# Two-part fp16 message split with range-derived power-of-two scaling, one-hot widening moved to ScalarE, and a reordered VectorE edge loop

A Trainium2 kernel in raw Bass, reviewed for correctness before it was run.

## The reference

~~~python
import numpy as np
import jax
import jax.numpy as jnp
def _softmax(x, axis=-1):
    return jax.nn.softmax(x, axis=axis)
def _gelu(x):
    return jax.nn.gelu(x, approximate=True)
def _silu(x):
    return jax.nn.silu(x)
def _sigmoid(x):
    return jax.nn.sigmoid(x)
def _layernorm(x, axis=-1, eps=1e-05):
    m = jnp.mean(x, axis=axis, keepdims=True)
    v = jnp.var(x, axis=axis, keepdims=True)
    return (x - m) / jnp.sqrt(v + eps)
def _scatter_add(tgt, idx, src, axis=0):
    return tgt.at[idx].add(src)
def _segment_sum(src, seg, n):
    return jax.ops.segment_sum(src, seg, n)
kernel_name = 'mk_gnn_preln_d2_gnn_r8_cfbc55'
def setup_inputs(seed: int=0):
    np.random.seed(seed)
    _w = jnp.asarray
    def _rec_inputs():
        import jax
        import jax.numpy as jnp
        _gk = jax.random.key(seed)
        x = -0.0009044 + 1 * jax.random.normal(jax.random.fold_in(_gk, 1), (12500, 16), jnp.float32)
        src = jax.random.randint(jax.random.fold_in(_gk, 2), (400000,), 0, 12500, jnp.int32)
        dst = jax.random.randint(jax.random.fold_in(_gk, 3), (400000,), 0, 12500, jnp.int32)
        _o = jnp.argsort(dst, stable=True)
        src = src[_o]
        dst = dst[_o]
        edge_attr_16 = 2.32446e-05 + 1 * jax.random.normal(jax.random.fold_in(_gk, 12), (400000, 16), jnp.float32)
        edge_attr_2 = 0.000411684 + 0.577418 * jax.random.normal(jax.random.fold_in(_gk, 13), (400000, 2), jnp.float32)
        return (x, src, dst, edge_attr_16, edge_attr_2)
    x, src, dst, edge_attr_16, edge_attr_2 = _rec_inputs()
    def _L0_gnn_setup():
        import jax, jax.numpy as jnp
        import numpy as np
        N_NODES = 12500
        N_EDGES = 200000
        F_IN = 16
        F_OUT = 16
        N_BASIS = 4
        def linear_basis(u, n):
            centers = jnp.linspace(-1.0, 1.0, n, dtype=u.dtype)
            dx = 2.0 / (n - 1)
            return jnp.maximum(0.0, 1.0 - jnp.abs(u[:, None] - centers[None, :]) / dx)
        key = jax.random.key(seed)
        k1, k2, k3, k4, k5 = jax.random.split(key, 5)
        x = jax.random.normal(k1, (N_NODES, F_IN), dtype=jnp.float32)
        edge_index = jax.random.randint(k2, (2, N_EDGES), 0, N_NODES, dtype=jnp.int64)
        edge_attr = jax.random.uniform(k3, (N_EDGES, 2), dtype=jnp.float32, minval=-1.0, maxval=1.0)
        weight = jax.random.uniform(k4, (N_BASIS, N_BASIS, F_IN, F_OUT), dtype=jnp.float32, minval=-0.05, maxval=0.05)
        return {'x': x, 'edge_index': edge_index, 'edge_attr': edge_attr, 'weight': weight}
    _L0_gnn_all = _L0_gnn_setup()
    _L0_gnn_in = {k: v for k, v in _L0_gnn_all.items() if k in ('weight',)}
    del _L0_gnn_all
    def _L1_gnn_setup():
        import jax, jax.numpy as jnp
        import numpy as np
        N_NODES = 6250
        N_EDGES = 62500
        IN_F = 16
        OUT_F = 16
        E_DIM = 16
        key = jax.random.key(seed)
        k1, k2, k3, k4, k5 = jax.random.split(key, 5)
        feat = jax.random.normal(k1, (N_NODES, IN_F), dtype=jnp.float32)
        efeat = jax.random.normal(k2, (N_EDGES, E_DIM), dtype=jnp.float32)
        W_e = jax.random.normal(k3, (E_DIM, IN_F * OUT_F), dtype=jnp.float32) * (1.0 / np.sqrt(E_DIM))
        b_e = jnp.zeros((IN_F * OUT_F,), dtype=jnp.float32)
        bias = jnp.zeros((OUT_F,), dtype=jnp.float32)
        src = jax.random.randint(k4, (N_EDGES,), 0, N_NODES, dtype=jnp.int32)
        dst = jax.random.randint(k5, (N_EDGES,), 0, N_NODES, dtype=jnp.int32)
        return {'feat': feat, 'efeat': efeat, 'W_e': W_e, 'b_e': b_e, 'bias': bias, 'src': src, 'dst': dst}
    _L1_gnn_all = _L1_gnn_setup()
    _L1_gnn_in = {k: v for k, v in _L1_gnn_all.items() if k in ('W_e', 'b_e', 'bias')}
    del _L1_gnn_all
    return {'x': x, 'src': src, 'dst': dst, 'edge_attr_16': edge_attr_16, 'edge_attr_2': edge_attr_2, 'L0_gnn_weight': _L0_gnn_in['weight'], 'L1_gnn_W_e': _L1_gnn_in['W_e'], 'L1_gnn_b_e': _L1_gnn_in['b_e'], 'L1_gnn_bias': _L1_gnn_in['bias']}
def reference(x, src, dst, edge_attr_16, edge_attr_2, L0_gnn_weight, L1_gnn_W_e, L1_gnn_b_e, L1_gnn_bias):
    import jax
    import jax.numpy as jnp
    def _L0_gnn_ref(x, edge_index, edge_attr, weight):
        import jax, jax.numpy as jnp
        import numpy as np
        N_NODES = 12500
        N_EDGES = 200000
        F_IN = 16
        F_OUT = 16
        N_BASIS = 4
        def linear_basis(u, n):
            centers = jnp.linspace(-1.0, 1.0, n, dtype=u.dtype)
            dx = 2.0 / (n - 1)
            return jnp.maximum(0.0, 1.0 - jnp.abs(u[:, None] - centers[None, :]) / dx)
        row, col = (edge_index[0], edge_index[1])
        x_j = x[col]
        bx = linear_basis(edge_attr[:, 0], N_BASIS)
        by = linear_basis(edge_attr[:, 1], N_BASIS)
        t = (bx[:, :, None] * by[:, None, :]).reshape(-1, N_BASIS * N_BASIS)
        w_flat = weight.reshape(N_BASIS * N_BASIS, F_IN, F_OUT)
        msg = jnp.zeros((x_j.shape[0], F_OUT), dtype=x.dtype)
        for k in range(N_BASIS * N_BASIS):
            msg = msg + t[:, k, None] * (x_j @ w_flat[k])
        out = jax.ops.segment_sum(msg, row, num_segments=N_NODES)
        return out
    def _L1_gnn_ref(feat, efeat, W_e, b_e, bias, src, dst):
        import jax, jax.numpy as jnp
        import numpy as np
        N_NODES = 6250
        N_EDGES = 62500
        IN_F = 16
        OUT_F = 16
        E_DIM = 16
        E = efeat.shape[0]
        N, in_f = feat.shape
        out_f = bias.shape[0]
        ew = (efeat @ W_e + b_e).reshape(E, in_f, out_f)
        msg = jnp.einsum('ei,eio->eo', feat[src], ew)
        summed = jax.ops.segment_sum(msg, dst, num_segments=N)
        cnt = jax.ops.segment_sum(jnp.ones((E,), feat.dtype), dst, num_segments=N)
        neigh = summed / jnp.maximum(cnt, 1.0)[:, None]
        return neigh + bias
    edge_index = jnp.stack([src, dst])
    h = jnp.maximum(_layernorm(x, axis=-1), 0.0)
    x = x + _L0_gnn_ref(h, edge_index, edge_attr_2, L0_gnn_weight)
    h = jnp.maximum(_layernorm(x, axis=-1), 0.0)
    x = x + _L1_gnn_ref(h, edge_attr_16, L1_gnn_W_e, L1_gnn_b_e, L1_gnn_bias, src, dst)
    return x
_drawn_inputs = setup_inputs
def setup_inputs(seed=0):
    import zlib
    import numpy as np
    out = dict(_drawn_inputs(seed))
    spreads = {'L1_gnn_b_e': (0.0, 0.1), 'L1_gnn_bias': (0.0, 0.1)}
    factors = {}
    for name, (base, spread) in spreads.items():
        noise = np.random.default_rng([zlib.crc32(name.encode()), seed]).standard_normal(out[name].shape)
        drawn = base * np.exp(spread * noise) if base else spread * noise
        out[name] = jnp.asarray(drawn.astype(out[name].dtype))
    for name, factor in factors.items():
        out[name] = (out[name] * factor).astype(out[name].dtype)
    return out
~~~

## The kernel before

This version passed the check below.

~~~python
from contextlib import ExitStack
import concourse.bass as bass
import numpy as np
from concourse import mybir
P = 128
N_NODES, N_EDGES, F = 12500, 400000, 16
LO = P // F
BLOCKS = -(-N_NODES // (P * LO))
PADDED = BLOCKS * P * LO
WHOLE = N_NODES // (P * LO)
TAIL_P = (N_NODES - WHOLE * P * LO) // LO
TAIL_LO = N_NODES - WHOLE * P * LO - TAIL_P * LO
HI = -(-N_NODES // LO)
BANKS = 4
HC = -(-HI // BANKS)
TILES = N_EDGES // P
GT = 5
SLOTS = 5
TURN = GT * SLOTS
TURNS = TILES // TURN
K = 16
NB = 4
PARTS = 3
KF = K * F
ROW = [KF, KF + F]
EPS = 1e-5
PQ = BLOCKS * LO
FREE = 1
def build(nc, x_in, src_in, dst_in, ea16_in, ea2_in, w0_in, we_in, be_in, bias_in, out):
    fp32, bf16, fp16, i32 = mybir.dt.float32, mybir.dt.bfloat16, mybir.dt.float16, mybir.dt.int32
    ALU, ACT, AX = mybir.AluOpType, mybir.ActivationFunctionType, mybir.AxisListType
    ds = bass.ds
    ctx = ExitStack()
    with ctx:
        def sb(name, shape, dt):
            return ctx.enter_context(nc.sbuf_tensor(name, shape, dt))
        def pb(name, shape, dt):
            return ctx.enter_context(nc.psum_tensor(name, shape, dt))
        def sem(name):
            return ctx.enter_context(nc.semaphore(name))
        table = [nc.dram_tensor(f"table{l}", (PADDED, ROW[l]), fp32, kind="Internal").ap() for l in (0, 1)]
        xs = sb("xs", [P, BLOCKS, P], fp32)
        hs = sb("hs", [P, BLOCKS, P], fp32)
        sq = sb("sq", [P, BLOCKS, P], fp32)
        stat = sb("stat", [P, 3, PQ], fp32)
        ends = [sb("dst_ids", [P, TILES], i32), sb("src_ids", [P, TILES], i32)]
        ea2 = sb("ea2", [P, TILES * 2], fp32)
        ident = sb("ident", [P, P], fp32)
        iota_hi = sb("iota_hi", [P, BANKS * HC], fp16)
        iota_lo = sb("iota_lo", [P, LO], fp32)
        iota_p = sb("iota_p", [P, P], fp32)
        iota_q = iota_p[:, 0:PQ]
        iota_row = sb("iota_row", [P, P], fp32)
        centers = sb("centers", [P, NB], fp32)
        zero = sb("zero", [P, HC], bf16)
        one = sb("one", [P, 1], fp32)
        bias_rows = sb("bias_rows", [P, F], fp32)
        w_nat = sb("w_nat", [F, 2, K, F], fp32)
        w_row = sb("w_row", [F, 2, ROW[1]], fp32)
        w_bd = [sb(f"w_bd{l}", [P, LO, ROW[l]], fp32) for l in (0, 1)]
        h_blk = sb("h_blk", [P, P], fp32)
        hT = sb("hT", [P, P], fp32)
        g_out = sb("g_out", [P, LO * ROW[1]], fp32)
        ids = sb("ids", [P, SLOTS, GT], i32)
        g = sb("g", [P, SLOTS, GT, ROW[1]], fp32)
        coef1 = sb("coef1", [P, SLOTS, GT, K], fp32)
        hats = sb("hats", [P, TURN, 2, NB], fp32)
        coef0 = sb("coef0", [P, TURN, K], fp32)
        prod = sb("prod", [P, GT, F, K], fp32)
        msg = sb("msg", [P, 2, GT, F], fp32)
        part = sb("part", [P, PARTS, GT, F], bf16)
        tgt_i = sb("tgt_i", [P, 4, TURN], i32)
        hi_f = sb("hi_f", [P, TURN], fp32)
        lo_f = sb("lo_f", [P, TURN], fp32)
        pq_f = sb("pq_f", [P, 2, TURN], fp32)
        oh_lo = sb("oh_lo", [P, TURN, LO], bf16)
        lhs = sb("lhs", [P, SLOTS, PARTS, GT, P], bf16)
        oh_hi = sb("oh_hi", [P, GT, BANKS, HC], bf16)
        sq_pq = sb("sq_pq", [P, GT, P + PQ], bf16)
        oh_pq = sb("oh_pq", [P, GT, P + PQ], bf16)
        acc_sb = sq[:, :, :].rearrange("p b c -> p (b c)")
        acc = pb("acc", [P, BANKS, 512], fp32)
        cnt = pb("cnt", [P, 512], fp32)
        ps_t = pb("ps_t", [P, 512], fp32)
        ps_g = pb("ps_g", [P, 2, 512], fp32)
        loads = sem("loads")
        w_loads, w_rows, bd_zero, bd_here = sem("w_loads"), sem("w_rows"), sem("bd_zero"), sem("bd_here")
        iota_made, ident_made, consts_made, tail_zero = (
            sem("iota_made"), sem("ident_made"), sem("consts_made"), sem("tail_zero"))
        dve_step = sem("dve_step")
        pool_step = sem("pool_step")
        act_step = sem("act_step")
        var_ready, sd_ready = sem("var_ready"), sem("sd_ready")
        h_ready = [sem(f"h_ready{l}") for l in (0, 1)]
        blk_ready = [sem(f"blk_ready{l}") for l in (0, 1)]
        blk_turned = [sem(f"blk_turned{l}") for l in (0, 1)]
        hT_ready = [sem(f"hT_ready{l}") for l in (0, 1)]
        g_made = [sem(f"g_made{l}") for l in (0, 1)]
        g_copied = [[sem(f"g_copied{l}_{b}") for b in (0, 1)] for l in (0, 1)]
        table_stored = [sem(f"table_stored{l}") for l in (0, 1)]
        ids_ready = [sem(f"ids_ready{l}") for l in (0, 1)]
        ids_settled = sem("ids_settled")
        rows_here = [[sem(f"rows_here{l}_{s}") for s in range(SLOTS)] for l in (0, 1)]
        rows_used = [[sem(f"rows_used{l}_{s}") for s in range(SLOTS)] for l in (0, 1)]
        coef_here = [sem(f"coef_here_{s}") for s in range(SLOTS)]
        pq_ready, pq_used = sem("pq_ready"), sem("pq_used")
        lhs_ready = [sem(f"lhs_ready{l}") for l in (0, 1)]
        hi_ready = [sem(f"hi_ready{l}") for l in (0, 1)]
        cnt_ready = sem("cnt_ready")
        tile_done = [[sem(f"tile_done{l}_{j}") for j in range(GT)] for l in (0, 1)]
        acc_done = [sem(f"acc_done{l}") for l in (0, 1)]
        acc_copied = [sem(f"acc_copied{l}") for l in (0, 1)]
        sums_turned = [sem(f"sums_turned{l}") for l in (0, 1)]
        sums_added = [sem(f"sums_added{l}") for l in (0, 1)]
        x_final, stored = sem("x_final"), sem("stored")
        N_LOADS = 7
        block = ctx.enter_context(nc.Block())
        @block.sync
        def _(sp):
            top = WHOLE * P * LO
            sp.wait_ge(tail_zero, 1)
            sp.dma_start(xs[:, 0:WHOLE, :], x_in[0:top, :].rearrange("(c p l) f -> p c (l f)", p=P, l=LO)).then_inc(loads, 16)
            sp.dma_start(xs[0:TAIL_P, WHOLE, :], x_in[top:top + TAIL_P * LO, :].rearrange("(p l) f -> p (l f)", l=LO)).then_inc(loads, 16)
            sp.dma_start(xs[TAIL_P:TAIL_P + 1, WHOLE, 0:TAIL_LO * F],
                         x_in[top + TAIL_P * LO:N_NODES, :].rearrange("(p l) f -> p (l f)", l=TAIL_LO)).then_inc(loads, 16)
            sp.dma_start(w_nat[:, 0, :, :], w0_in.rearrange("u v i o -> i (u v) o")).then_inc(w_loads, 16)
            sp.dma_start(w_nat[:, 1, :, :], we_in.rearrange("d (i o) -> i d o", o=F)).then_inc(w_loads, 16)
            sp.dma_start(w_row[:, 1, KF:KF + F], be_in.rearrange("(i o) -> i o", o=F)).then_inc(w_loads, 16)
            sp.dma_start(ends[0][:, :], dst_in.rearrange("(p t) -> p t", p=P)).then_inc(loads, 16)
            sp.dma_start(ends[1][:, :], src_in.rearrange("(p t) -> p t", p=P)).then_inc(loads, 16)
            sp.dma_start(ea2[:, :], ea2_in.rearrange("(p t) c -> p (t c)", p=P)).then_inc(loads, 16)
            sp.dma_start(bias_rows[:, :], bias_in.rearrange("(a o) -> a o", a=1).to_broadcast([P, F])).then_inc(loads, 16)
            sp.wait_ge(w_rows, 1)
            sp.wait_ge(bd_zero, 1)
            for l in (0, 1):
                for lo in range(LO):
                    sp.dma_start(w_bd[l][F * lo:F * lo + F, lo, :], w_row[:, l, 0:ROW[l]]).then_inc(bd_here, 16)
            for l in (0, 1):
                rows = table[l].rearrange("(c p l) r -> c p (l r)", p=P, l=LO)
                with sp.Fori(0, BLOCKS) as c:
                    for b in (0, 1):
                        sp.wait_ge(g_copied[l][b], (c + 1) * (LO // 2) + FREE)
                    sp.dma_start(rows[ds(c, 1), :, :].rearrange("a p r -> (a p) r"),
                                 g_out[:, 0:LO * ROW[l]]).then_inc(table_stored[l], 16)
                if l == 1:
                    ea = ea16_in.rearrange("(p t) d -> p (t d)", p=P)
                    with sp.Fori(0, TURNS) as i:
                        for s in range(SLOTS):
                            sp.wait_ge(rows_used[1][s], FREE + i)
                            sp.dma_start(coef1[:, s, :, :].rearrange("p t d -> p (t d)"),
                                         ea[:, ds(i * (TURN * K) + s * GT * K, GT * K)]).then_inc(coef_here[s], 16)
            sp.wait_ge(x_final, 1)
            sp.dma_start(out[0:top, :].rearrange("(c p l) f -> p c (l f)", p=P, l=LO), hs[:, 0:WHOLE, :]).then_inc(stored, 16)
            sp.dma_start(out[top:top + TAIL_P * LO, :].rearrange("(p l) f -> p (l f)", l=LO), hs[0:TAIL_P, WHOLE, :]).then_inc(stored, 16)
            sp.dma_start(out[top + TAIL_P * LO:N_NODES, :].rearrange("(p l) f -> p (l f)", l=TAIL_LO),
                         hs[TAIL_P:TAIL_P + 1, WHOLE, 0:TAIL_LO * F]).then_inc(stored, 16)
            sp.wait_ge(stored, 3 * 16)
        @block.gpsimd
        def _(pool):
            nc.gpsimd.iota(iota_p[:, :], [[1, P]], base=0, channel_multiplier=0, allow_small_or_imprecise_dtypes=True).then_inc(iota_made, 1)
            nc.gpsimd.iota(iota_row[:, :], [[0, P]], base=0, channel_multiplier=1, allow_small_or_imprecise_dtypes=True).then_inc(iota_made, 1)
            nc.gpsimd.iota(iota_lo[:, :], [[1, LO]], base=0, channel_multiplier=0, allow_small_or_imprecise_dtypes=True).then_inc(iota_made, 1)
            nc.gpsimd.iota(iota_hi[:, :], [[1, BANKS * HC]], base=0, channel_multiplier=0, allow_small_or_imprecise_dtypes=True).then_inc(iota_made, 1)
            pool.wait_ge(loads, 16 * N_LOADS)
            for l in (0, 1):
                pool.wait_ge(table_stored[l], 16 * (FREE + BLOCKS))
                with pool.Fori(0, TURNS) as i:
                    for s in range(SLOTS):
                        pool.wait_ge(rows_used[l][s], FREE + i)
                        nc.gpsimd.tensor_copy(ids[:, s, :], ends[l][:, ds(i * TURN + s * GT, GT)]).then_inc(ids_ready[l], 1)
                        pool.wait_ge(ids_ready[l], i * SLOTS + s + 1)
                        pool.sem_inc(ids_settled, 1)
                        for j in range(GT):
                            nc.gpsimd.indirect_dma_start(
                                out=g[:, s, j, 0:ROW[l]], out_offset=None, in_=table[l],
                                in_offset=bass.IndirectOffsetOnAxis(ap=ids[:, s, j:j + 1], axis=0),
                            ).then_inc(rows_here[l][s], 16)
        @block.scalar
        def _(act):
            for l in (0, 1):
                act.sem_inc(table_stored[l], 16 * FREE)
                act.sem_inc(hT_ready[l], FREE)
                for b in (0, 1):
                    act.sem_inc(g_copied[l][b], FREE)
                act.wait_ge(var_ready, l + 1)
                nc.scalar.activation(stat[:, 2, :], stat[:, 1, :], ACT.Sqrt).then_inc(sd_ready, 1)
                with act.Fori(0, BLOCKS) as c:
                    act.wait_ge(blk_turned[l], FREE + c + 1)
                    act.wait_ge(g_made[l], FREE + c * LO)
                    nc.scalar.copy(hT[:, :], ps_t[:, 0:P]).then_inc(hT_ready[l], 1)
                    act.wait_ge(table_stored[l], (FREE + c) * 16)
                    for lo in range(LO):
                        act.wait_ge(g_made[l], c * LO + (FREE + lo + 1))
                        nc.scalar.copy(g_out[:, lo * ROW[l]:(lo + 1) * ROW[l]],
                                       ps_g[:, lo % 2, 0:ROW[l]]).then_inc(g_copied[l][lo % 2], 1)
            act.sem_inc(pq_used, FREE)
            with act.Fori(0, TURNS) as i:
                act.wait_ge(pq_ready, i + 1)
                for s in range(SLOTS):
                    for j in range(GT):
                        t = s * GT + j
                        act.wait_ge(tile_done[1][j], i * SLOTS + (FREE + s))
                        a = nc.scalar.activation(sq_pq[:, j, 0:P], iota_p[:, :], ACT.Square, bias=pq_f[:, 0, t:t + 1])
                        a.then_inc(act_step, 1)
                        a = nc.scalar.activation(sq_pq[:, j, P:P + PQ], iota_q, ACT.Square, bias=pq_f[:, 1, t:t + 1])
                        a.then_inc(act_step, 1)
                        if t == TURN - 1:
                            act.wait_ge(act_step, (i + 1) * (2 * TURN))
                        else:
                            act.wait_ge(act_step, i * (2 * TURN) + 2 * (t + 1))
                        nc.scalar.activation(oh_pq[:, j, :], sq_pq[:, j, :], ACT.Relu, bias=one[:, :], scale=-1.0).then_inc(cnt_ready, 1)
                act.wait_ge(cnt_ready, (i + 1) * TURN)
                act.sem_inc(pq_used, 1)
        @block.vector
        def _(dve):
            count = [0]
            def link(ins):
                count[0] += 1
                ins.then_inc(dve_step, 1)
                dve.wait_ge(dve_step, count[0])
            nc.vector.memset(xs[:, WHOLE, :], 0.0).then_inc(tail_zero, 1)
            nc.vector.memset(w_bd[0][:, :, :], 0.0)
            link(nc.vector.memset(w_bd[1][:, :, :], 0.0))
            dve.sem_inc(bd_zero, 1)
            nc.vector.memset(zero[:, :], 0.0)
            for u in range(NB):
                nc.vector.memset(centers[:, u:u + 1], float(np.linspace(-1.0, 1.0, NB, dtype=np.float32)[u]))
            link(nc.vector.memset(one[:, :], 1.0))
            dve.sem_inc(consts_made, 1)
            dve.wait_ge(iota_made, 4)
            nc.vector.tensor_tensor(ident[:, :], iota_p[:, :], iota_row[:, :], ALU.is_equal).then_inc(ident_made, 1)
            dve.wait_ge(w_loads, 3 * 16)
            for l in (0, 1):
                last = nc.vector.tensor_copy(w_row[:, l, 0:KF].rearrange("i (o k) -> i o k", k=K),
                                             w_nat[:, l, :, :].rearrange("i k o -> i o k"))
            last.then_inc(w_rows, 1)
            dve.wait_ge(loads, 16 * N_LOADS)
            def node_view(t):
                return t[:, :, :].rearrange("p b (l f) -> p (b l) f", f=F)
            def over_features(i):
                return stat[:, i, :].unsqueeze(2).to_broadcast([P, PQ, F])
            for l in (0, 1):
                for s in range(SLOTS):
                    dve.sem_inc(rows_used[l][s], FREE)
                link(nc.vector.tensor_reduce(stat[:, 0, :], node_view(xs), AX.X, ALU.add))
                link(nc.vector.tensor_scalar(stat[:, 0, :], stat[:, 0, :], 1.0 / F, None, ALU.mult))
                link(nc.vector.tensor_tensor(node_view(hs), node_view(xs), over_features(0), ALU.subtract))
                link(nc.vector.tensor_tensor(sq[:, :, :], hs[:, :, :], hs[:, :, :], ALU.mult))
                link(nc.vector.tensor_reduce(stat[:, 1, :], node_view(sq), AX.X, ALU.add))
                nc.vector.tensor_scalar(stat[:, 1, :], stat[:, 1, :], 1.0 / F, EPS, ALU.mult, ALU.add).then_inc(var_ready, 1)
                dve.wait_ge(sd_ready, l + 1)
                link(nc.vector.reciprocal(stat[:, 0, :], stat[:, 2, :]))
                link(nc.vector.tensor_tensor(node_view(hs), node_view(hs), over_features(0), ALU.mult))
                link(nc.vector.tensor_scalar(hs[:, :, :], hs[:, :, :], 0.0, None, ALU.max))
                with dve.Fori(0, BLOCKS) as c:
                    dve.wait_ge(blk_turned[l], FREE + c)
                    nc.vector.tensor_copy(h_blk[:, :], hs[:, ds(c, 1), :].rearrange("p a c -> p (a c)")).then_inc(blk_ready[l], 1)
                base = count[0]
                per_turn = [0]
                def edge_turn(i, steps):
                    at = [0]
                    def chain(ins):
                        at[0] += 1
                        ins.then_inc(dve_step, 1)
                        dve.wait_ge(dve_step, i * steps + (base + at[0]))
                    to = ends[1 - l][:, ds(i * TURN, TURN)]
                    nc.vector.tensor_scalar(tgt_i[:, 0, :], to, 3, None, ALU.logical_shift_right)
                    if l == 1:
                        nc.vector.tensor_scalar(tgt_i[:, 2, :], to, 3, P - 1, ALU.logical_shift_right, ALU.bitwise_and)
                        nc.vector.tensor_scalar(tgt_i[:, 3, :], to, 10, 3, ALU.logical_shift_right, ALU.logical_shift_left)
                    chain(nc.vector.tensor_scalar(tgt_i[:, 1, :], to, LO - 1, None, ALU.bitwise_and))
                    nc.vector.tensor_copy(hi_f[:, :], tgt_i[:, 0, :])
                    chain(nc.vector.tensor_copy(lo_f[:, :], tgt_i[:, 1, :]))
                    chain(nc.vector.tensor_tensor(oh_lo[:, :, :], lo_f[:, :].unsqueeze(2).to_broadcast([P, TURN, LO]),
                                                  iota_lo[:, :].unsqueeze(1).to_broadcast([P, TURN, LO]), ALU.is_equal))
                    if l == 1:
                        dve.wait_ge(pq_used, FREE + i)
                        nc.vector.tensor_scalar(pq_f[:, 0, :], tgt_i[:, 2, :], -1.0, None, ALU.mult)
                        chain(nc.vector.tensor_tensor(pq_f[:, 1, :], tgt_i[:, 3, :], lo_f[:, :], ALU.add))
                        chain(nc.vector.tensor_scalar(pq_f[:, 1, :], pq_f[:, 1, :], -1.0, None, ALU.mult))
                        dve.sem_inc(pq_ready, 1)
                    if l == 0:
                        h3 = hats[:, :, :, :].rearrange("p t a u -> p (t a) u")
                        chain(nc.vector.tensor_tensor(h3, ea2[:, ds(i * (2 * TURN), 2 * TURN)].unsqueeze(2).to_broadcast([P, 2 * TURN, NB]),
                                                      centers[:, :].unsqueeze(1).to_broadcast([P, 2 * TURN, NB]), ALU.subtract))
                        chain(nc.vector.tensor_scalar(h3, h3, (NB - 1) / 2.0, None, ALU.mult))
                        chain(nc.vector.scalar_tensor_tensor(out=h3, in0=h3, scalar=-1.0, in1=h3, op0=ALU.mult, op1=ALU.min))
                        chain(nc.vector.tensor_scalar(h3, h3, 1.0, 0.0, ALU.add, ALU.max))
                        chain(nc.vector.tensor_tensor(coef0[:, :, :].rearrange("p t (u v) -> p t u v", v=NB),
                                                      hats[:, :, 0, :].unsqueeze(3).to_broadcast([P, TURN, NB, NB]),
                                                      hats[:, :, 1, :].unsqueeze(2).to_broadcast([P, TURN, NB, NB]), ALU.mult))
                    for s in range(SLOTS):
                        dve.wait_ge(rows_here[l][s], (i + 1) * (16 * GT))
                        if l == 1:
                            dve.wait_ge(coef_here[s], (i + 1) * 16)
                        c = coef0[:, s * GT:(s + 1) * GT, :] if l == 0 else coef1[:, s, :, :]
                        chain(nc.vector.tensor_tensor(prod[:, :, :, :], g[:, s, :, 0:KF].rearrange("p t (o k) -> p t o k", k=K),
                                                      c.unsqueeze(2).to_broadcast([P, GT, F, K]), ALU.mult))
                        m = msg[:, 0, :, :]
                        chain(nc.vector.tensor_reduce(m, prod[:, :, :, :], AX.X, ALU.add))
                        if l == 1:
                            chain(nc.vector.tensor_tensor(m, m, g[:, s, :, KF:KF + F], ALU.add))
                        dve.sem_inc(rows_used[l][s], 1)
                        chain(nc.vector.tensor_copy(part[:, 0, :, :], m))
                        chain(nc.vector.tensor_tensor(msg[:, 1, :, :], m, part[:, 0, :, :], ALU.subtract))
                        chain(nc.vector.tensor_copy(part[:, 1, :, :], msg[:, 1, :, :]))
                        chain(nc.vector.tensor_tensor(part[:, 2, :, :], msg[:, 1, :, :], part[:, 1, :, :], ALU.subtract))
                        for q in range(PARTS):
                            last = nc.vector.tensor_tensor(
                                lhs[:, s, q, :, :].rearrange("p t (l f) -> p t l f", f=F),
                                oh_lo[:, s * GT:(s + 1) * GT, :].unsqueeze(3).to_broadcast([P, GT, LO, F]),
                                part[:, q, :, :].unsqueeze(2).to_broadcast([P, GT, LO, F]), ALU.mult)
                        last.then_inc(lhs_ready[l], 1)
                        for j in range(GT):
                            dve.wait_ge(tile_done[l][j], i * SLOTS + (FREE + s))
                            nc.vector.tensor_scalar(oh_hi[:, j, :, :].rearrange("p b c -> p (b c)"), iota_hi[:, :],
                                                    hi_f[:, s * GT + j:s * GT + j + 1], None, ALU.is_equal).then_inc(hi_ready[l], 1)
                    return at[0]
                steps = (3 + 5 + SLOTS * 6) if l == 0 else (3 + 2 + SLOTS * 7)
                with dve.Fori(0, TURNS) as i:
                    assert edge_turn(i, steps) == steps
                count[0] = base + steps * TURNS
                dve.wait_ge(acc_done[l], 1)
                link(nc.vector.memset(acc_sb[:, BANKS * HC:], 0.0))
                link(nc.vector.tensor_copy(acc_sb[:, 0:BANKS * HC].rearrange("p (b c) -> p b c", b=BANKS), acc[:, :, 0:HC]))
                dve.sem_inc(acc_copied[l], 1)
                if l == 1:
                    link(nc.vector.tensor_scalar(stat[:, 0, :], cnt[:, 0:PQ], 1.0, None, ALU.max))
                    link(nc.vector.reciprocal(stat[:, 1, :], stat[:, 0, :]))
                for c in range(BLOCKS):
                    dve.wait_ge(sums_turned[l], c + 1)
                    src = ps_g[:, c % 2, 0:P]
                    if l == 0:
                        nc.vector.tensor_tensor(xs[:, c, :], xs[:, c, :], src, ALU.add).then_inc(sums_added[l], 1)
                    else:
                        nc.vector.tensor_copy(hs[:, c, :], src).then_inc(sums_added[l], 1)
                dve.wait_ge(sums_added[l], BLOCKS)
            link(nc.vector.tensor_tensor(node_view(hs), node_view(hs), over_features(1), ALU.mult))
            link(nc.vector.tensor_tensor(node_view(hs), node_view(hs), bias_rows[:, :].unsqueeze(1).to_broadcast([P, PQ, F]), ALU.add))
            nc.vector.tensor_tensor(hs[:, :, :], hs[:, :, :], xs[:, :, :], ALU.add).then_inc(x_final, 1)
        @block.tensor
        def _(pe):
            pe.wait_ge(ident_made, 1)
            pe.wait_ge(consts_made, 1)
            pe.wait_ge(bd_here, 2 * LO * 16)
            for l in (0, 1):
                pe.sem_inc(blk_turned[l], FREE)
                pe.sem_inc(g_made[l], FREE)
                for j in range(GT):
                    pe.sem_inc(tile_done[l][j], FREE)
                with pe.Fori(0, BLOCKS) as c:
                    pe.wait_ge(blk_ready[l], c + 1)
                    pe.wait_ge(hT_ready[l], FREE + c)
                    nc.tensor.transpose(ps_t[:, 0:P], h_blk[:, :], ident[:, :]).then_inc(blk_turned[l], 1)
                    pe.wait_ge(hT_ready[l], c + (FREE + 1))
                    for lo in range(LO):
                        pe.wait_ge(g_copied[l][lo % 2], c * (LO // 2) + (FREE + lo // 2))
                        nc.tensor.matmul(ps_g[:, lo % 2, 0:ROW[l]], hT[:, :], w_bd[l][:, lo, :],
                                         start=True, stop=True).then_inc(g_made[l], 1)
                for b in range(BANKS):
                    nc.tensor.matmul(acc[:, b, 0:HC], zero[:, 0:P], zero[:, :], start=True, stop=False)
                if l == 1:
                    nc.tensor.matmul(cnt[:, 0:PQ], zero[:, 0:P], zero[:, 0:PQ], start=True, stop=False)
                with pe.Fori(0, TURNS) as i:
                    for s in range(SLOTS):
                        pe.wait_ge(lhs_ready[l], i * SLOTS + s + 1)
                        for j in range(GT):
                            pe.wait_ge(hi_ready[l], i * TURN + s * GT + j + 1)
                            if l == 1:
                                pe.wait_ge(cnt_ready, i * TURN + s * GT + j + 1)
                                nc.tensor.matmul(cnt[:, 0:PQ], oh_pq[:, j, 0:P], oh_pq[:, j, P:P + PQ], start=False, stop=False)
                            for q in range(PARTS):
                                for b in range(BANKS):
                                    last = nc.tensor.matmul(acc[:, b, 0:HC], lhs[:, s, q, j, :], oh_hi[:, j, b, :],
                                                            start=False, stop=False)
                            last.then_inc(tile_done[l][j], 1)
                if l == 1:
                    nc.tensor.matmul(cnt[:, 0:PQ], zero[:, 0:P], zero[:, 0:PQ], start=False, stop=True)
                for b in range(BANKS):
                    last = nc.tensor.matmul(acc[:, b, 0:HC], zero[:, 0:P], zero[:, :], start=False, stop=True)
                last.then_inc(acc_done[l], 1)
                pe.wait_ge(acc_copied[l], 1)
                for c in range(BLOCKS):
                    if c >= 2:
                        pe.wait_ge(sums_added[l], c - 1)
                    nc.tensor.transpose(ps_g[:, c % 2, 0:P], acc_sb[:, c * P:(c + 1) * P], ident[:, :]).then_inc(sums_turned[l], 1)
_INS = ["x", "src", "dst", "edge_attr_16", "edge_attr_2", "L0_gnn_weight", "L1_gnn_W_e", "L1_gnn_b_e", "L1_gnn_bias"]
def kernel(**inputs):
    import concourse.bacc as bacc
    from concourse.bass_utils import run_bass_kernel_spmd
    nc = bacc.Bacc("TRN2", target_bir_lowering=False, num_devices=1)
    arrays, args = {}, []
    for name in _INS:
        a = np.ascontiguousarray(inputs[name])
        arrays[f"in_{name}"] = a
        args.append(nc.dram_tensor(f"in_{name}", a.shape, mybir.dt.from_np(a.dtype), kind="ExternalInput").ap())
    out = nc.dram_tensor("out", (N_NODES, F), mybir.dt.float32, kind="ExternalOutput").ap()
    build(nc, *args, out)
    r = run_bass_kernel_spmd(nc, [arrays], core_ids=[0])
    return r.results[0]["out"]
~~~

## The change

The scatter matmul previously carried each fp32 message as three bf16 parts. This version scales the node tables by a power of two taken from the largest weight and edge attribute, so two fp16 parts suffice, and divides the scale back out when the sums are added. ScalarE now expands the low one-hot into `wide_lo`. VectorE fills the waits between its dependent steps with the high one-hots.

~~~diff
--- before.py
+++ after.py
@@ -19,17 +19,21 @@
 TURN = GT * SLOTS
 TURNS = TILES // TURN
 K = 16
 NB = 4
-PARTS = 3
+PARTS = 2
 KF = K * F
 ROW = [KF, KF + F]
 EPS = 1e-5
+SCALE = [2.0 ** 10, 2.0 ** 6]
+M_LEAST, M_MOST = 2.0 ** -100, 2.0 ** 110
+EXPONENT_BITS = 0x7F800000
 PQ = BLOCKS * LO
 FREE = 1
 def build(nc, x_in, src_in, dst_in, ea16_in, ea2_in, w0_in, we_in, be_in, bias_in, out):
     fp32, bf16, fp16, i32 = mybir.dt.float32, mybir.dt.bfloat16, mybir.dt.float16, mybir.dt.int32
     ALU, ACT, AX = mybir.AluOpType, mybir.ActivationFunctionType, mybir.AxisListType
+    MAX_ALL = bass.bass_isa.ReduceOp.max
     ds = bass.ds
     ctx = ExitStack()
     with ctx:
         def sb(name, shape, dt):
@@ -51,14 +55,19 @@
         iota_p = sb("iota_p", [P, P], fp32)
         iota_q = iota_p[:, 0:PQ]
         iota_row = sb("iota_row", [P, P], fp32)
         centers = sb("centers", [P, NB], fp32)
-        zero = sb("zero", [P, HC], bf16)
+        zero = sb("zero", [P, HC], fp16)
         one = sb("one", [P, 1], fp32)
         bias_rows = sb("bias_rows", [P, F], fp32)
         w_nat = sb("w_nat", [F, 2, K, F], fp32)
         w_row = sb("w_row", [F, 2, ROW[1]], fp32)
         w_bd = [sb(f"w_bd{l}", [P, LO, ROW[l]], fp32) for l in (0, 1)]
+        largest = sb("largest", [P, 4], fp32)
+        largest_all = sb("largest_all", [P, 4], fp32)
+        ea_max = sb("ea_max", [P, TURNS], fp32)
+        pow2 = sb("pow2", [P, 2], fp32)
+        scale = sb("scale", [P, 2], fp32)
         h_blk = sb("h_blk", [P, P], fp32)
         hT = sb("hT", [P, P], fp32)
         g_out = sb("g_out", [P, LO * ROW[1]], fp32)
         ids = sb("ids", [P, SLOTS, GT], i32)
@@ -67,16 +76,17 @@
         hats = sb("hats", [P, TURN, 2, NB], fp32)
         coef0 = sb("coef0", [P, TURN, K], fp32)
         prod = sb("prod", [P, GT, F, K], fp32)
         msg = sb("msg", [P, 2, GT, F], fp32)
-        part = sb("part", [P, PARTS, GT, F], bf16)
+        part = sb("part", [P, PARTS, GT, F], fp16)
         tgt_i = sb("tgt_i", [P, 4, TURN], i32)
         hi_f = sb("hi_f", [P, TURN], fp32)
         lo_f = sb("lo_f", [P, TURN], fp32)
         pq_f = sb("pq_f", [P, 2, TURN], fp32)
-        oh_lo = sb("oh_lo", [P, TURN, LO], bf16)
-        lhs = sb("lhs", [P, SLOTS, PARTS, GT, P], bf16)
-        oh_hi = sb("oh_hi", [P, GT, BANKS, HC], bf16)
+        oh_lo = sb("oh_lo", [P, TURN, LO], fp16)
+        wide_lo = sb("wide_lo", [P, SLOTS, GT, P], fp16)
+        lhs = sb("lhs", [P, SLOTS, PARTS, GT, P], fp16)
+        oh_hi = sb("oh_hi", [P, GT, BANKS, HC], fp16)
         sq_pq = sb("sq_pq", [P, GT, P + PQ], bf16)
         oh_pq = sb("oh_pq", [P, GT, P + PQ], bf16)
         acc_sb = sq[:, :, :].rearrange("p b c -> p (b c)")
         acc = pb("acc", [P, BANKS, 512], fp32)
@@ -102,8 +112,12 @@
         ids_settled = sem("ids_settled")
         rows_here = [[sem(f"rows_here{l}_{s}") for s in range(SLOTS)] for l in (0, 1)]
         rows_used = [[sem(f"rows_used{l}_{s}") for s in range(SLOTS)] for l in (0, 1)]
         coef_here = [sem(f"coef_here_{s}") for s in range(SLOTS)]
+        ea_here, ea_used = sem("ea_here"), sem("ea_used")
+        largest_ready, largest_shared, scale_ready = sem("largest_ready"), sem("largest_shared"), sem("scale_ready")
+        lo_ready = [sem(f"lo_ready{l}") for l in (0, 1)]
+        wide_ready = [sem(f"wide_ready{l}") for l in (0, 1)]
         pq_ready, pq_used = sem("pq_ready"), sem("pq_used")
         lhs_ready = [sem(f"lhs_ready{l}") for l in (0, 1)]
         hi_ready = [sem(f"hi_ready{l}") for l in (0, 1)]
         cnt_ready = sem("cnt_ready")
@@ -141,10 +155,16 @@
                     for b in (0, 1):
                         sp.wait_ge(g_copied[l][b], (c + 1) * (LO // 2) + FREE)
                     sp.dma_start(rows[ds(c, 1), :, :].rearrange("a p r -> (a p) r"),
                                  g_out[:, 0:LO * ROW[l]]).then_inc(table_stored[l], 16)
-                if l == 1:
-                    ea = ea16_in.rearrange("(p t) d -> p (t d)", p=P)
+                ea = ea16_in.rearrange("(p t) d -> p (t d)", p=P)
+                if l == 0:
+                    with sp.Fori(0, TURNS) as i:
+                        sp.wait_ge(ea_used, FREE + i)
+                        sp.dma_start(coef1[:, :, :, :].rearrange("p s t d -> p (s t d)"),
+                                     ea[:, ds(i * (TURN * K), TURN * K)]).then_inc(ea_here, 16)
+                    sp.wait_ge(ea_used, FREE + TURNS)
+                else:
                     with sp.Fori(0, TURNS) as i:
                         for s in range(SLOTS):
                             sp.wait_ge(rows_used[1][s], FREE + i)
                             sp.dma_start(coef1[:, s, :, :].rearrange("p t d -> p (t d)"),
@@ -162,8 +182,10 @@
             nc.gpsimd.iota(iota_lo[:, :], [[1, LO]], base=0, channel_multiplier=0, allow_small_or_imprecise_dtypes=True).then_inc(iota_made, 1)
             nc.gpsimd.iota(iota_hi[:, :], [[1, BANKS * HC]], base=0, channel_multiplier=0, allow_small_or_imprecise_dtypes=True).then_inc(iota_made, 1)
             pool.wait_ge(loads, 16 * N_LOADS)
             for l in (0, 1):
+                pool.wait_ge(largest_ready, l + 1)
+                nc.gpsimd.partition_all_reduce(largest_all[:, 3 * l:3 + l], largest[:, 3 * l:3 + l], P, MAX_ALL).then_inc(largest_shared, 1)
                 pool.wait_ge(table_stored[l], 16 * (FREE + BLOCKS))
                 with pool.Fori(0, TURNS) as i:
                     for s in range(SLOTS):
                         pool.wait_ge(rows_used[l][s], FREE + i)
@@ -176,28 +198,40 @@
                                 in_offset=bass.IndirectOffsetOnAxis(ap=ids[:, s, j:j + 1], axis=0),
                             ).then_inc(rows_here[l][s], 16)
         @block.scalar
         def _(act):
+            def widen(l, s):
+                nc.scalar.copy(wide_lo[:, s, :, :].rearrange("p t (l f) -> p (t l) f", f=F),
+                               oh_lo[:, s * GT:(s + 1) * GT, :].rearrange("p t l -> p (t l)").unsqueeze(2)
+                               .to_broadcast([P, GT * LO, F])).then_inc(wide_ready[l], 1)
             for l in (0, 1):
                 act.sem_inc(table_stored[l], 16 * FREE)
                 act.sem_inc(hT_ready[l], FREE)
                 for b in (0, 1):
                     act.sem_inc(g_copied[l][b], FREE)
                 act.wait_ge(var_ready, l + 1)
                 nc.scalar.activation(stat[:, 2, :], stat[:, 1, :], ACT.Sqrt).then_inc(sd_ready, 1)
+                act.wait_ge(scale_ready, l + 1)
                 with act.Fori(0, BLOCKS) as c:
                     act.wait_ge(blk_turned[l], FREE + c + 1)
                     act.wait_ge(g_made[l], FREE + c * LO)
                     nc.scalar.copy(hT[:, :], ps_t[:, 0:P]).then_inc(hT_ready[l], 1)
                     act.wait_ge(table_stored[l], (FREE + c) * 16)
                     for lo in range(LO):
                         act.wait_ge(g_made[l], c * LO + (FREE + lo + 1))
-                        nc.scalar.copy(g_out[:, lo * ROW[l]:(lo + 1) * ROW[l]],
-                                       ps_g[:, lo % 2, 0:ROW[l]]).then_inc(g_copied[l][lo % 2], 1)
+                        nc.scalar.activation(g_out[:, lo * ROW[l]:(lo + 1) * ROW[l]], ps_g[:, lo % 2, 0:ROW[l]],
+                                             ACT.Copy, scale=scale[:, l:l + 1]).then_inc(g_copied[l][lo % 2], 1)
+                if l == 0:
+                    with act.Fori(0, TURNS) as i:
+                        act.wait_ge(lo_ready[0], i + 1)
+                        for s in range(SLOTS):
+                            widen(0, s)
             act.sem_inc(pq_used, FREE)
             with act.Fori(0, TURNS) as i:
                 act.wait_ge(pq_ready, i + 1)
+                act.wait_ge(lo_ready[1], i + 1)
                 for s in range(SLOTS):
+                    widen(1, s)
                     for j in range(GT):
                         t = s * GT + j
                         act.wait_ge(tile_done[1][j], i * SLOTS + (FREE + s))
                         a = nc.scalar.activation(sq_pq[:, j, 0:P], iota_p[:, :], ACT.Square, bias=pq_f[:, 0, t:t + 1])
@@ -229,8 +263,13 @@
             dve.sem_inc(consts_made, 1)
             dve.wait_ge(iota_made, 4)
             nc.vector.tensor_tensor(ident[:, :], iota_p[:, :], iota_row[:, :], ALU.is_equal).then_inc(ident_made, 1)
             dve.wait_ge(w_loads, 3 * 16)
+            link(nc.vector.memset(largest[:, :], 0.0))
+            nc.vector.tensor_reduce(largest[0:F, 0:2], w_nat[:, :, :, :].rearrange("i l k o -> i l (k o)"), AX.X, ALU.max,
+                                    apply_absolute_value=True)
+            link(nc.vector.tensor_reduce(largest[0:F, 2:3], w_row[:, 1, KF:KF + F], AX.X, ALU.max, apply_absolute_value=True))
+            dve.sem_inc(largest_ready, 1)
             for l in (0, 1):
                 last = nc.vector.tensor_copy(w_row[:, l, 0:KF].rearrange("i (o k) -> i o k", k=K),
                                              w_nat[:, l, :, :].rearrange("i k o -> i o k"))
             last.then_inc(w_rows, 1)
@@ -241,8 +280,10 @@
                 return stat[:, i, :].unsqueeze(2).to_broadcast([P, PQ, F])
             for l in (0, 1):
                 for s in range(SLOTS):
                     dve.sem_inc(rows_used[l][s], FREE)
+                if l == 0:
+                    dve.sem_inc(ea_used, FREE)
                 link(nc.vector.tensor_reduce(stat[:, 0, :], node_view(xs), AX.X, ALU.add))
                 link(nc.vector.tensor_scalar(stat[:, 0, :], stat[:, 0, :], 1.0 / F, None, ALU.mult))
                 link(nc.vector.tensor_tensor(node_view(hs), node_view(xs), over_features(0), ALU.subtract))
                 link(nc.vector.tensor_tensor(sq[:, :, :], hs[:, :, :], hs[:, :, :], ALU.mult))
@@ -251,19 +292,37 @@
                 dve.wait_ge(sd_ready, l + 1)
                 link(nc.vector.reciprocal(stat[:, 0, :], stat[:, 2, :]))
                 link(nc.vector.tensor_tensor(node_view(hs), node_view(hs), over_features(0), ALU.mult))
                 link(nc.vector.tensor_scalar(hs[:, :, :], hs[:, :, :], 0.0, None, ALU.max))
+                if l == 0:
+                    dve.wait_ge(largest_shared, 1)
+                    big = largest_all[:, 0:1]
+                else:
+                    dve.wait_ge(largest_shared, 2)
+                    link(nc.vector.tensor_tensor(largest_all[:, 1:2], largest_all[:, 1:2], largest_all[:, 2:3], ALU.max))
+                    link(nc.vector.tensor_scalar(largest_all[:, 3:4], largest_all[:, 3:4], 1.0, None, ALU.max))
+                    link(nc.vector.tensor_tensor(largest_all[:, 1:2], largest_all[:, 1:2], largest_all[:, 3:4], ALU.mult))
+                    big = largest_all[:, 1:2]
+                p2 = pow2[:, l:l + 1]
+                link(nc.vector.tensor_scalar(p2, big, M_LEAST, M_MOST, ALU.max, ALU.min))
+                link(nc.vector.tensor_scalar(p2.bitcast(i32), p2.bitcast(i32), EXPONENT_BITS, None, ALU.bitwise_and))
+                link(nc.vector.tensor_scalar(p2, p2, 1.0 / SCALE[l], None, ALU.mult))
+                nc.vector.reciprocal(scale[:, l:l + 1], p2).then_inc(scale_ready, 1)
                 with dve.Fori(0, BLOCKS) as c:
                     dve.wait_ge(blk_turned[l], FREE + c)
                     nc.vector.tensor_copy(h_blk[:, :], hs[:, ds(c, 1), :].rearrange("p a c -> p (a c)")).then_inc(blk_ready[l], 1)
                 base = count[0]
                 per_turn = [0]
                 def edge_turn(i, steps):
                     at = [0]
-                    def chain(ins):
+                    def step(ins):
                         at[0] += 1
                         ins.then_inc(dve_step, 1)
-                        dve.wait_ge(dve_step, i * steps + (base + at[0]))
+                        return at[0]
+                    def after(n):
+                        dve.wait_ge(dve_step, i * steps + (base + n))
+                    def chain(ins):
+                        after(step(ins))
                     to = ends[1 - l][:, ds(i * TURN, TURN)]
                     nc.vector.tensor_scalar(tgt_i[:, 0, :], to, 3, None, ALU.logical_shift_right)
                     if l == 1:
                         nc.vector.tensor_scalar(tgt_i[:, 2, :], to, 3, P - 1, ALU.logical_shift_right, ALU.bitwise_and)
@@ -272,15 +331,19 @@
                     nc.vector.tensor_copy(hi_f[:, :], tgt_i[:, 0, :])
                     chain(nc.vector.tensor_copy(lo_f[:, :], tgt_i[:, 1, :]))
                     chain(nc.vector.tensor_tensor(oh_lo[:, :, :], lo_f[:, :].unsqueeze(2).to_broadcast([P, TURN, LO]),
                                                   iota_lo[:, :].unsqueeze(1).to_broadcast([P, TURN, LO]), ALU.is_equal))
+                    dve.sem_inc(lo_ready[l], 1)
                     if l == 1:
                         dve.wait_ge(pq_used, FREE + i)
                         nc.vector.tensor_scalar(pq_f[:, 0, :], tgt_i[:, 2, :], -1.0, None, ALU.mult)
                         chain(nc.vector.tensor_tensor(pq_f[:, 1, :], tgt_i[:, 3, :], lo_f[:, :], ALU.add))
                         chain(nc.vector.tensor_scalar(pq_f[:, 1, :], pq_f[:, 1, :], -1.0, None, ALU.mult))
                         dve.sem_inc(pq_ready, 1)
                     if l == 0:
+                        dve.wait_ge(ea_here, (i + 1) * 16)
+                        nc.vector.tensor_reduce(ea_max[:, ds(i, 1)], coef1[:, :, :, :].rearrange("p s t d -> p (s t d)"),
+                                                AX.X, ALU.max, apply_absolute_value=True).then_inc(ea_used, 1)
                         h3 = hats[:, :, :, :].rearrange("p t a u -> p (t a) u")
                         chain(nc.vector.tensor_tensor(h3, ea2[:, ds(i * (2 * TURN), 2 * TURN)].unsqueeze(2).to_broadcast([P, 2 * TURN, NB]),
                                                       centers[:, :].unsqueeze(1).to_broadcast([P, 2 * TURN, NB]), ALU.subtract))
                         chain(nc.vector.tensor_scalar(h3, h3, (NB - 1) / 2.0, None, ALU.mult))
@@ -289,52 +352,69 @@
                         chain(nc.vector.tensor_tensor(coef0[:, :, :].rearrange("p t (u v) -> p t u v", v=NB),
                                                       hats[:, :, 0, :].unsqueeze(3).to_broadcast([P, TURN, NB, NB]),
                                                       hats[:, :, 1, :].unsqueeze(2).to_broadcast([P, TURN, NB, NB]), ALU.mult))
                     for s in range(SLOTS):
+                        def hi_onehot(j):
+                            dve.wait_ge(tile_done[l][j], i * SLOTS + (FREE + s))
+                            nc.vector.tensor_scalar(oh_hi[:, j, :, :].rearrange("p b c -> p (b c)"), iota_hi[:, :],
+                                                    hi_f[:, s * GT + j:s * GT + j + 1], None, ALU.is_equal).then_inc(hi_ready[l], 1)
+                        def left_operand(q):
+                            return nc.vector.tensor_tensor(
+                                lhs[:, s, q, :, :].rearrange("p t (l f) -> p t l f", f=F),
+                                wide_lo[:, s, :, :].rearrange("p t (l f) -> p t l f", f=F),
+                                part[:, q, :, :].unsqueeze(2).to_broadcast([P, GT, LO, F]), ALU.mult)
                         dve.wait_ge(rows_here[l][s], (i + 1) * (16 * GT))
                         if l == 1:
                             dve.wait_ge(coef_here[s], (i + 1) * 16)
                         c = coef0[:, s * GT:(s + 1) * GT, :] if l == 0 else coef1[:, s, :, :]
-                        chain(nc.vector.tensor_tensor(prod[:, :, :, :], g[:, s, :, 0:KF].rearrange("p t (o k) -> p t o k", k=K),
-                                                      c.unsqueeze(2).to_broadcast([P, GT, F, K]), ALU.mult))
                         m = msg[:, 0, :, :]
-                        chain(nc.vector.tensor_reduce(m, prod[:, :, :, :], AX.X, ALU.add))
+                        multiplied = step(nc.vector.tensor_tensor(prod[:, :, :, :], g[:, s, :, 0:KF].rearrange("p t (o k) -> p t o k", k=K),
+                                                                  c.unsqueeze(2).to_broadcast([P, GT, F, K]), ALU.mult))
+                        hi_onehot(0)
+                        after(multiplied)
+                        if l == 0:
+                            dve.sem_inc(rows_used[l][s], 1)
+                        summed = step(nc.vector.tensor_reduce(m, prod[:, :, :, :], AX.X, ALU.add))
+                        hi_onehot(1)
+                        after(summed)
                         if l == 1:
-                            chain(nc.vector.tensor_tensor(m, m, g[:, s, :, KF:KF + F], ALU.add))
-                        dve.sem_inc(rows_used[l][s], 1)
-                        chain(nc.vector.tensor_copy(part[:, 0, :, :], m))
-                        chain(nc.vector.tensor_tensor(msg[:, 1, :, :], m, part[:, 0, :, :], ALU.subtract))
-                        chain(nc.vector.tensor_copy(part[:, 1, :, :], msg[:, 1, :, :]))
-                        chain(nc.vector.tensor_tensor(part[:, 2, :, :], msg[:, 1, :, :], part[:, 1, :, :], ALU.subtract))
-                        for q in range(PARTS):
-                            last = nc.vector.tensor_tensor(
-                                lhs[:, s, q, :, :].rearrange("p t (l f) -> p t l f", f=F),
-                                oh_lo[:, s * GT:(s + 1) * GT, :].unsqueeze(3).to_broadcast([P, GT, LO, F]),
-                                part[:, q, :, :].unsqueeze(2).to_broadcast([P, GT, LO, F]), ALU.mult)
-                        last.then_inc(lhs_ready[l], 1)
-                        for j in range(GT):
-                            dve.wait_ge(tile_done[l][j], i * SLOTS + (FREE + s))
-                            nc.vector.tensor_scalar(oh_hi[:, j, :, :].rearrange("p b c -> p (b c)"), iota_hi[:, :],
-                                                    hi_f[:, s * GT + j:s * GT + j + 1], None, ALU.is_equal).then_inc(hi_ready[l], 1)
+                            summed = step(nc.vector.tensor_tensor(m, m, g[:, s, :, KF:KF + F], ALU.add))
+                            hi_onehot(2)
+                            after(summed)
+                            dve.sem_inc(rows_used[l][s], 1)
+                        rounded = step(nc.vector.tensor_copy(part[:, 0, :, :], m))
+                        hi_onehot(2 + l)
+                        after(rounded)
+                        rest = step(nc.vector.tensor_tensor(part[:, 1, :, :], m, part[:, 0, :, :], ALU.subtract))
+                        dve.wait_ge(wide_ready[l], i * SLOTS + (s + 1))
+                        left_operand(0)
+                        after(rest)
+                        left_operand(1).then_inc(lhs_ready[l], 1)
+                        for j in range(3 + l, GT):
+                            hi_onehot(j)
                     return at[0]
-                steps = (3 + 5 + SLOTS * 6) if l == 0 else (3 + 2 + SLOTS * 7)
+                steps = (3 + 5 + SLOTS * 4) if l == 0 else (3 + 2 + SLOTS * 5)
                 with dve.Fori(0, TURNS) as i:
                     assert edge_turn(i, steps) == steps
                 count[0] = base + steps * TURNS
                 dve.wait_ge(acc_done[l], 1)
                 link(nc.vector.memset(acc_sb[:, BANKS * HC:], 0.0))
                 link(nc.vector.tensor_copy(acc_sb[:, 0:BANKS * HC].rearrange("p (b c) -> p b c", b=BANKS), acc[:, :, 0:HC]))
                 dve.sem_inc(acc_copied[l], 1)
+                if l == 0:
+                    link(nc.vector.tensor_reduce(largest[:, 3:4], ea_max[:, :], AX.X, ALU.max))
+                    dve.sem_inc(largest_ready, 1)
                 if l == 1:
                     link(nc.vector.tensor_scalar(stat[:, 0, :], cnt[:, 0:PQ], 1.0, None, ALU.max))
                     link(nc.vector.reciprocal(stat[:, 1, :], stat[:, 0, :]))
                 for c in range(BLOCKS):
                     dve.wait_ge(sums_turned[l], c + 1)
                     src = ps_g[:, c % 2, 0:P]
                     if l == 0:
-                        nc.vector.tensor_tensor(xs[:, c, :], xs[:, c, :], src, ALU.add).then_inc(sums_added[l], 1)
+                        nc.vector.scalar_tensor_tensor(out=xs[:, c, :], in0=src, scalar=pow2[:, 0:1], in1=xs[:, c, :],
+                                                       op0=ALU.mult, op1=ALU.add).then_inc(sums_added[l], 1)
                     else:
-                        nc.vector.tensor_copy(hs[:, c, :], src).then_inc(sums_added[l], 1)
+                        nc.vector.tensor_scalar(hs[:, c, :], src, pow2[:, 1:2], None, ALU.mult).then_inc(sums_added[l], 1)
                 dve.wait_ge(sums_added[l], BLOCKS)
             link(nc.vector.tensor_tensor(node_view(hs), node_view(hs), over_features(1), ALU.mult))
             link(nc.vector.tensor_tensor(node_view(hs), node_view(hs), bias_rows[:, :].unsqueeze(1).to_broadcast([P, PQ, F]), ALU.add))
             nc.vector.tensor_tensor(hs[:, :, :], hs[:, :, :], xs[:, :, :], ALU.add).then_inc(x_final, 1)
~~~

## The check

The check is the build for the chip, then a run in the instruction-level simulator with its race detector on. The run must end, and the outputs must be finite and agree with the reference within bounds. The ways it can end:

A. it passes
B. a data race: two accesses to the same memory (SBUF, PSUM or DRAM) that nothing orders, a PSUM bank conflict among them
C. a semaphore race: a wait that different increments can meet, or an increment or clear that is not ordered with a wait and can change what the wait sees
D. deadlock or hang: instructions wait on each other for ever, whether the build finds the cycle, the simulator stops, or the run times out
E. NaN or inf turns up in an output or on the way
F. wrong values: finite, but they differ from the reference by more than the check allows
G. a read of memory that was never written or still holds another tile's data, or an access out of bounds
H. the build refuses the kernel: no space, an operand or instruction that the hardware rules do not allow, or a check of the builder such as low-precision accumulation
I. the chip stops the program with an error

## The review, before the run

**`wide_lo` and `oh_lo` (ScalarE against VectorE).** `widen` reads `oh_lo` after `act.wait_ge(lo_ready[l], i + 1)`, and that increment follows the chained wait on the `oh_lo` write. VectorE waits `wide_ready[l] >= i * SLOTS + (s + 1)` in all five slots. Every widen of turn i is therefore done before turn i+1 rewrites `oh_lo`.

In the other direction, turn i+1's widen needs the next `lo_ready`. That comes after three chained VectorE steps, so turn i's `left_operand` reads are finished. The older code relied on the same in-order completion, reading `tgt_i[:, 0]` after a wait on the later `tgt_i[:, 1]` write. The change from layer 0 to layer 1 is covered by the same waits.

**`hi_ready` order.** PE assumes j = 0..4. Layer 0 issues 0, 1, 2, then `range(3, 5)`. Layer 1 issues 0, 1, 2, 3, then 4. Both are in order with five increments per slot.

**`dve_step` counts.** Layer 0 has 3 + 5 + 5·4 = 28, and layer 1 has 3 + 2 + 5·5 = 30. Both equal `steps`. `after(rest)` uses the recorded number, and no later step falls between.

**Deadlock.** For global slot n in layer 1:
- VectorE's early one-hots need PE to have finished the matching tiles of slot n-1.
- Those tiles need `cnt_ready` from ScalarE's slot n-1, which needs PE's slot n-2.
- ScalarE issues `widen(1, s)` at the head of slot n, after its slot n-1 work. All dependencies point backwards.
- At a turn boundary, `pq_used` needs ScalarE to finish its last slot, which needs PE only through the slot before it.

In layer 0, ScalarE reaches its widen loop after the table blocks, and SP reaches its edge-attribute loop after the table stores. Neither holds up work it depends on.

**`coef1` used twice.** In layer 0 one DMA is in flight at a time: SP waits `ea_used >= FREE + i`, and VectorE waits `ea_here >= (i + 1) * 16`. SP then waits `FREE + TURNS` before layer 1 reuses the buffer. The loop covers 125 × 400 = 50000 columns, the whole row.

**`g` released earlier.** Layer 0 increments `rows_used` after the multiply has completed, and that is the only reader of `g`. Layer 1 also reads `KF:KF + F` and releases after that add.

**`lhs`, `part`, `prod`.** Writing `lhs[:, s]` in slot n needs PE done with slot n-5, and the `tile_done` waits already guarantee more. The `part` and `prod` reuses follow waited steps on the same engine.

**Scale path.** `largest` is zeroed on all partitions, then filled on 16. Pool reduces columns 0:3, later 3:4, ordered by `largest_ready` and `largest_shared`. `pow2` is linked before its users, and ScalarE waits on `scale_ready`. The mask 0x7F800000 fits int32 and is also exact in fp32.

**Numerics.** Layer-normed ReLU features sum to at most 8.
- Layer 0: |msg| ≤ 8·big with big / 2^e < 2, so it stays below 8·2·1024 = 16384.
- Layer 1: at most (128 + 8)·big, so it stays below 136·2·64 = 17408.

Both are under fp16's 65504. Two 11-bit parts give about 22 bits. With typical scaled messages from tens to about a thousand, fp16's subnormal floor does not matter. Multiplying by a 0/1 one-hot is exact, PSUM accumulates in fp32, and the scale is a power of two. `iota_hi` reaches 1563, which is exact in fp16.

**Space and operand rules.** SBUF comes to about 186 KB per partition, under the roughly 208 KiB the Trainium skill's SBUF page gives as usable. `zero`, `lhs` and `oh_hi` are all fp16, so each matmul has matching operands. `scalar_tensor_tensor` takes one PSUM and one SBUF tensor. About ten semaphores are added.

**Least trusted place.** `partition_all_reduce` on [128, 3] and [128, 1] slices comes first, along with `apply_absolute_value=True` and the activation `Copy` with a per-partition scale. These builder forms are new here. Their shapes, dtypes and ordering are consistent, and nothing in the code contradicts them.

A 85%, B 4%, C 2%, D 2%, E 1%, F 2%, G 1%, H 3%, I 0%.

Forecast: A

## The result

The version passed the check.

## Which parts matter

Each of these was run through the same check:

- the change without its part at lines 293 to 336 (from `dve.wait_ge(rows_here[l][s], (i + 1) * (16 * GT))`) of the kernel before: was refused by the build ("IndexError: index 2 for dimension 1 is out of range [0, 2) for [128, 2, 5, 16]. Note bass does not support negative indexing. /   line 461, in kernel: build(nc, *args, out) /   line 248, in build: @block.vector")

## Why

The build, the simulator run with its race detector and the comparison all passed. The one run with a part left out tells little about ordering. With the old per-slot body restored under `PARTS = 2`, the build stopped at "index 2 for dimension 1 is out of range [0, 2)", because that body writes a third part. It shows only that the new body and the new `PARTS` belong together. The rest follows from reading the code.

**`oh_lo` and `wide_lo`.** ScalarE reads `oh_lo` only after `lo_ready`, which VectorE raises after the chained write. VectorE waits `dve.wait_ge(wide_ready[l], i * SLOTS + (s + 1))` in all five slots, so every widen of a turn is done before the next turn rewrites `oh_lo`. The next turn's widen needs the next `lo_ready`, which follows three chained steps issued after the old `left_operand` reads. Raising `lo_ready` at the top of the turn would have let ScalarE read a stale one-hot (not run).

**High one-hots moved forward.** PE counts `hi_ready` as i·25 + s·5 + j + 1, so the order must be j = 0 to 4, once each. Layer 0 issues 0, 1, 2 and then `range(3, 5)`. Layer 1 issues 0, 1, 2, 3 and then 4. With `range(3, GT)` in both layers, layer 1 would count six increments per slot, and PE could read a one-hot too early (not run).

In slot n, `hi_onehot(0)` waits for n + 1 on `tile_done[l][0]`. One is the `FREE` credit, so tile 0 of slot n-1 is done. VectorE issued everything that tile needs in slot n-1. In layer 1 its `cnt_ready` comes from ScalarE, which waits for PE's slot n-2. No wait points forward. The same wait shows slot n-5 long finished before `lhs[:, s]` is rewritten.

**`dve_step`.** Layer 0 takes 3 + 5 + 5·4 = 28 steps a turn and layer 1 takes 3 + 2 + 5·5 = 30, and the `assert` checks both. No `step` lies between a recorded number and its `after`, and each wait names the recorded number of its instruction. The high one-hots and `left_operand` stay out of this count.

**`g` and `coef1`.** Layer 0 frees `g` after the multiply, its only reader. Layer 1 frees it after the add of `g[:, s, :, KF:KF + F]`; layer 0's early release there would race the gather with the add (not run). For `coef1`, `sp.wait_ge(ea_used, FREE + i)` keeps one load in flight, and `FREE + TURNS` closes the scan before layer 1.

**Scale.** Pool reduces `largest` after `largest_ready`, VectorE waits on `largest_shared`, and ScalarE waits on `scale_ready`. Before the first `largest_ready`, VectorE waits on Pool for the four iotas alone (`iota_made`), which Pool issues ahead of its own waits, so there is no cycle there.

**Range.** A layer-normed row of 16 has zero sum and square sum at most 16, so its positive entries sum to at most 8. The products of the hats sum to at most 1, so a scaled layer 0 message is below 8·2·1024 = 16384. In layer 1 each edge weight is at most 16·|ea|·|W| + |b|, which gives 136·2·64 = 17408. Both lie under fp16's 65504. With 2^10 in layer 1 the bound would be 278528, past that limit in the worst case; whether the test data would reach it is not run.

**Not settled.** How close the two-part split comes to the bounds of the check is not shown. No run isolates the scale, the widening on ScalarE or the early release of `g`.

## On a chip

The pass does not show speed: `hi_onehot` is a `tensor_scalar`, and if it enters a 2-port mode it locks GpSimd out of the shared SBUF ports while the gathers need their descriptors written (the Trainium skill's SBUF page). Whether `partition_all_reduce` and the VectorE reciprocal give the simulator's exact values on the chip rests on nothing shown.

## The review in hindsight

The forecast of A was right. What decided it was counting: 28 and 30 `dve_step` increments, five in-order `hi_ready` increments per slot in both layers, and "All dependencies point backwards", traced for slots n, n-1 and n-2. The release points of `g` were also told apart correctly by layer.

Two steps were thinner than they read. "Layer 0: |msg| ≤ 8·big" needs the hat products to sum to at most 1, which the review never states. "the tile_done waits already guarantee more" was not worked out; the wait in `hi_onehot(0)` gives it in one line. Both conclusions hold. The least trusted place, the new builder forms, was closed only by their plausibility, and the build and the simulator accepted them.

## What to carry to other kernels

When work is moved into the gaps between dependent steps, recount each semaphore by layer and by trip: the order its increments are issued in, how many there are per trip, and which instruction each wait value names. When a buffer is released earlier, list every reader in every variant of the loop, since one variant may read a column the other does not. A change in the number of parts of a split must reach every body that indexes the parts; here the build refused the mixture.
